# A change to a kernel

A Trainium2 kernel in raw Bass. Each change is traced through the code before it is run; then its result is given, and at the end why.

## The inputs

From the reference program:

~~~python
kernel_name = 'mk_conv_preact_d4_conv_nchw16_r2_c6fa05'
~~~

The reference program's inputs, by name, type and shape:

~~~text
x: float32 [8, 16, 112, 112]
L0_conv_w_qkv: float32 [48, 16]
L0_conv_w_proj: float32 [16, 16]
L0_conv_b_proj: float32 [16]
L0_conv_rel_pos_h: float32 [7, 1]
L0_conv_rel_pos_w: float32 [7, 1]
L1_conv_weight: float32 [16, 144]
L2_conv_W: float32 [4, 4, 48, 48, 3, 3]
L2_conv_b: float32 [4, 4, 48]
L3_conv_weight_int8: float32 [16, 16, 3, 3]
L3_conv_scale_weight: float32 [16]
L3_conv_bias: float32 [16]
~~~

## The kernel

This version passes the check below. Parts that the changes do not touch are left out, as marked.

~~~python
import numpy as np
import concourse.bass as bass
from concourse import mybir
from contextlib import ExitStack
FP32 = mybir.dt.float32
BF16 = mybir.dt.bfloat16
ALU = mybir.AluOpType
ACT = mybir.ActivationFunctionType
AX = mybir.AxisListType
B, CH, H, W = 8, 16, 112, 112
PW = 4
WPX = PW * PW
BLK = 7
BROWS = H // BLK
BP = BLK * CH
WROWS = BROWS // PW
CHUNK = PW * W
NWIN = W // PW
SUBS = 4
SW = NWIN // SUBS
G = H // 2
HG = G // 2
XP = W + 2
EPS = 1e-5
COLS, ROWS = 4, 4
PARTS = {("C", 0): (0, G // 4, G // 2, 3 * G // 4, G), ("I", 0): (0, G // 4, G // 2, 3 * G // 4, G), (3, 1): (0, G // 2, G)}
CONV_BANKS = 4
RIGHT, UP, DOWN = 0, 1, 2
def cell_outs(col, row):
    if col == COLS - 1:
        return [RIGHT] if row == ROWS - 1 else [DOWN]
    return {0: [RIGHT, DOWN], ROWS - 1: [RIGHT, UP]}.get(row, [RIGHT, UP, DOWN])
def cell_inputs(col, row):
    if col == 0:
        return [], [0]
    return [0, 1], ([2] if 0 < row < ROWS - 1 else [])
CELLS = [(c, r) for c in range(COLS) for r in range(ROWS)]
SLOTS = 4
def x_step(n_out):
    return {3: 2, 2: 2, 1: 4}[n_out]
def period(n_out):
    return {3: 4, 2: 2, 1: 4}[n_out]
def turns(n_out):
    return {3: 3, 2: 1, 1: 1}[n_out]
def strip_rows(n_out):
    return {3: 14, 2: 8, 1: 14}[n_out]
def slot_place(n_out, turn, slot):
    x, which = divmod(turn + slot, n_out)
    return turn + x, which
def passes(n_out, pair, single):
    xs = x_step(n_out)
    got = [("pair", x) for x in range(-1, xs + 1)] if pair else []
    return got + ([("single", x) for x in range(-1, xs + 1, 2)] if single else [])
def n_outs(n):
    return len(cell_outs(*CELLS[n])) if n >= 0 else 1
def w_width(n):
    return 32 * x_step(n_outs(n)) * n_outs(n)
def cell_passes(n):
    col, row = CELLS[n]
    return passes(len(cell_outs(col, row)), *cell_inputs(col, row))
W_SIZES = [len(cell_passes(n)) * w_width(n) for n in range(len(CELLS))]
W_FIRST = np.cumsum([0] + W_SIZES).tolist()
CONV1_PASSES = passes(1, [], [0])
def out_place(col, row, out):
    if out == RIGHT:
        return (row, 0)
    if out == UP:
        return (row - 1, 1)
    return (3, 1) if row == 2 and col > 0 else ("C", 0)
CONV1_CELL = 14
STRIPS = []
for _n in range(len(CELLS)):
    STRIPS += [(_n, g, q) for g in range(0, G, strip_rows(n_outs(_n))) for q in range(turns(n_outs(_n)))]
NS = len(STRIPS)
N1 = G // strip_rows(1)
LAST = len(CELLS) - 1
CELL_END = [1 + max(k for k, x in enumerate(STRIPS) if x[0] == n) for n in range(len(CELLS))]
CELL_START = [0] + CELL_END[:-1]
VEC_FIRST, VEC_LAST = 0, 3
VEC_START, VEC_END = CELL_START[VEC_FIRST], CELL_END[VEC_LAST]
NV = VEC_END - VEC_START
ADDED_BASE = 4
def bank_of(k):
    return (k - CELL_START[LAST] if k >= CELL_START[LAST] else k) % CONV_BANKS
def bank_before(k):
    earlier = [j for j in range(k) if bank_of(j) == bank_of(k)]
    return earlier[-1] if earlier else None
def strip_time():
    t, out = 0, []
    for s, g, q in STRIPS:
        if (s, g, q) == (CONV1_CELL, 0, 0):
            t += len(CONV1_PASSES) * G * W // 4
        out.append(t)
        t += len(cell_passes(s)) * strip_rows(n_outs(s)) * W // period(n_outs(s))
    return out, t
STRIP_T, IMAGE_T = strip_time()
NSUB = WROWS * SUBS
SUB0, SUB_DT = 0.183, 0.0318
def side_table(rows):
    rows = sorted(rows)
    table, k = [], 0
    for t in STRIP_T:
        upto = [r for r in rows if r[0] * IMAGE_T <= t]
        table.append(rows[k:len(upto)])
        k = len(upto)
    assert k == len(rows)
    return table
def _at(k):
    return STRIP_T[k] / IMAGE_T - 1e-6
def _between_groups(t):
    return min(_at(k) for k, x in enumerate(STRIPS) if x[2] == 0 and _at(k) >= t)
def _sub_t(j):
    return SUB0 + SUB_DT * j
PE_SIDE = side_table(
    [(_at(CELL_START[4] + 1), 0, "mean0", 0), (_at(CELL_START[4] + 2), 0, "var0", 0)]
    + [(_between_groups(_sub_t(SUBS * k) - 0.040), 1, "qkv", k) for k in range(WROWS)]
    + [(_between_groups(_sub_t(SUBS * k + SUBS - 1) + 0.075), 2, "proj", k) for k in range(WROWS)]
    + [(0.765, 3, "mean1", 0), (0.775, 3, "var1", 0)])
ACT_SIDE = side_table(
    [(_sub_t(SUBS * k) - 0.060, 0, "norm", k) for k in range(WROWS)]
    + [(_between_groups(_sub_t(SUBS * k) - 0.040) + 0.005, 1, "qkv", k) for k in range(WROWS)]
    + [(_sub_t(j) + 0.021, 2, "exp", j) for j in range(NSUB)])
def conv_block(nc, x, wqkv, wproj, bproj, rel_bias, w1, wc, bc, w3, sw3, b3, g_blk, g_pair, g_own, ident, out):
    ctx = ExitStack()
    with ctx:
        def sb(name, shape, dt=FP32):
            return ctx.enter_context(nc.sbuf_tensor(name, shape, dt))
        def sem(name):
            return ctx.enter_context(nc.semaphore(name))
        x1_dram = nc.dram_tensor("x1_scratch", [CH, H, W], FP32, kind="Internal").ap()
        x3_dram = nc.dram_tensor("x3_scratch", [B, 2 * CH, G * W], FP32, kind="Internal").ap()
        prm_dram = nc.dram_tensor("prm_scratch", [3, B * 2 * CH], FP32, kind="Internal").ap()
        P = [sb(f"pair{r}", [128, G, XP]) for r in range(ROWS)]
        C = sb("single", [128, G, XP])
        XR = sb("stream", [64, G, W])
        X2, X1 = XR[0:32], XR[32:64]
        w_conv = [sb(f"w_cells{k}", [128, max(W_SIZES)]) for k in range(2)]
        w_c1 = sb("w_conv1", [128, len(CONV1_PASSES) * 128])
        b_cell = sb("b_cells", [128, 3 * len(CELLS)])
        wq_sb = sb("w_qkv_sb", [BP, 3, BP])
        wp_sb = sb("w_proj_sb", [BP, BP])
        bp_sb = sb("b_proj_sb", [BP, 1])
        relb = sb("rel_bias_sb", [BP, WPX * WPX])
        gb = sb("g_blk_sb", [BP, BP])
        gp = sb("g_pair_sb", [BP, 64])
        go = sb("g_own_sb", [64, 64])
        zero_row = sb("zero_row", [CH, XP])
        minus_half = sb("minus_half", [128, B])
        X = sb("x_block", [BP, BROWS * W])
        QKV = sb("qkv", [BP, 2, 3, CHUNK])
        E = sb("scores", [BP, 2, SW, WPX * WPX])
        mx = sb("score_max", [BP, SW * WPX])
        den = sb("softmax_sum", [BP, SW * WPX])
        num = sb("weighted_sum", [BP, SW * WPX])
        att = sb("att", [BP, 2, CHUNK])
        st0 = sb("stats0", [BP, WROWS, 6])
        st2 = sb("stats2", [64, 4 * N1, 6])
        mv0 = sb("meanvar0", [BP, 2])
        mv1 = sb("meanvar1", [BP, 2])
        mv2 = sb("meanvar2", [64, 2])
        cur3 = sb("meanvar3", [32, 4])
        all3 = sb("meanvar3_all", [32, 4, B])
        nm0 = sb("norm0", [BP, 4])
        nm1 = sb("norm1", [64, 4])
        nm2 = sb("norm2", [64, 4])
        nm3 = sb("norm3", [32, 4, B])
        dev1 = sb("deviation1", [BP, 1])
        ext = sb("extremes", [32, 2, B])
        prmF = sb("prm_last", [128, 2, 2])
        scF = sb("scale_last", [128, 8])
        swF = sb("sw_last", [128, 2])
        conv_bank = [ctx.enter_context(nc.psum_tensor(f"conv_bank{k}", [128, 512], FP32))
                     for k in range(CONV_BANKS)]
        side_ps = ctx.enter_context(nc.psum_tensor("side_banks", [128, 3, 512], FP32))
        stat_ps = ctx.enter_context(nc.psum_tensor("stat_bank", [128, 512], FP32))
        relw = E[:, 0, 0, :]
        STAT = stat_ps[:, CHUNK:512]
        first_E = [E[:, 0], E[:, 1]] + [
            P[1][:].rearrange("p g x -> p (g x)")[0:BP, h * SW * WPX * WPX:(h + 1) * SW * WPX * WPX]
            .rearrange("p (w a) -> p w a", w=SW) for h in range(2)]
        eye = w_conv[1][0:BP, 0:BP]
        first_max = [mx, num]
        def row_max(m):
            return m[:].unsqueeze(2).to_broadcast([BP, SW * WPX, WPX])
        def first_sum(kind, j):
            return conv_bank[2 * (kind == "num") + j % 2][0:BP, 0:SW * WPX]
        flat = [t[:].rearrange("p g x -> p (g x)") for t in (*P, C)]
        XF = [flat[t][:, 0:G * W] for t in range(2)]
        VF = flat[2]
        Q = [flat[3].bitcast(BF16)[:, t * G * XP:(t + 1) * G * XP].rearrange("p (g x) -> p g x", g=G)
             for t in range(2)]
        QH = [flat[4].bitcast(BF16)[:, t * G * XP:(t + 1) * G * XP].rearrange("p (g x) -> p g x", g=G)
# ... lines 193 to 232 left out
        x3_stored = sem("x3_stored")
        halo = {(t, g): [sem(f"halo_{t}_{g}_{h}") for h in range(len(PARTS.get((t, g), (0, G))) - 1)]
                for t, g in [(r, g) for r in range(ROWS) for g in range(2)] + [("C", 0), ("I", 0)]}
        amax_ready = sem("amax_ready")
# ... lines 237 to 254 left out
        reads = {}
        for s in range(-1, len(CELLS)):
            if s <= 0:
                filled["in", s] = ("I", 0), n_batches["I", 0]
                n_batches["I", 0] += 1
                keys = [("I", 0)]
            else:
                pair, single = cell_inputs(*CELLS[s])
                keys = [(CELLS[s][1], g) for g in pair] + [("C", 0)] * len(single)
            reads[s] = [(k, n_batches[k] - 1) for k in keys]
            if 0 <= s < LAST:
                for o in cell_outs(*CELLS[s]):
                    key = out_place(*CELLS[s], o)
                    filled[s, o] = key, n_batches[key]
                    n_batches[key] += 1
        def part_rows(key, h):
            return PARTS.get(key, (0, G))[h:h + 2]
        def edges(key, h):
            lo, hi = part_rows(key, h)
            return [(0, 0)] * (lo == 0) + [(G - 1, 16)] * (hi == G)
        def halo_dmas(key, h):
            n = len(edges(key, h))
            return {"C": 5, "I": 5 + 2 * n, 0: 2 + n}.get(key[0], 2)
        def halo_value(i, key, batch, h):
            return (i * n_batches[key] + (batch + 1)) * halo_dmas(key, h) * 16
        def tensor_of(key):
            return {"C": C, "I": P[0]}.get(key[0]) or P[key[0]]
        def wait_relu(eng, i, k):
            eng.wait_ge(relu_done, i * NS + k + 1)
            if VEC_START <= k < VEC_END:
                if eng is nc.sync:
                    eng.sem_inc(sp_held, 1)
                eng.wait_ge(vec_relu_done, i * NV + k - VEC_START + 1)
        def wait_strip(eng, i, k):
            n, g, turn = STRIPS[k]
            eng.wait_ge(conv_done, i * NS + k - turn + turns(n_outs(n)))
            for key, batch in reads[n] if n < LAST and turn == 0 else []:
                if tensor_of(key) in [tensor_of(filled[n, o][0]) for o in cell_outs(*CELLS[n])]:
                    for h in range(1, len(halo[key])):
                        if g <= part_rows(key, h)[0] - 1 < g + strip_rows(n_outs(n)):
                            eng.wait_ge(halo[key][h], halo_value(i, key, batch, h))
        def slot_operands(k, slot):
            n, g, turn = STRIPS[k]
            outs, ng = cell_outs(*CELLS[n]), strip_rows(n_outs(n))
            x, which = slot_place(len(outs), turn, slot)
            at = slice(32 * slot, 32 * slot + 32)
            src = conv_bank[bank_of(k)][at, 0:ng * W // period(len(outs))].rearrange("p (g j) -> p g j", g=ng)
            if n == LAST:
                dst = src
            else:
                key = filled[n, outs[which]][0]
                dst = pixels(tensor_of(key), 32 * key[1], 32 * key[1] + 32, g, n, x)
            b = 3 * n + outs[which]
            return dst, src, b_cell[at, b:b + 1]
        def pixels(T, lo, hi, g, s, x):
            step = period(n_outs(s))
            return T[lo:hi, g:g + strip_rows(n_outs(s)), 1 + x:1 + x + W - step + 1:step]
        block = ctx.enter_context(nc.Block())
        @block.sync
        def _(sp):
            def load_x(i):
                sp.dma_start(X[:],
                             x[i].rearrange("c (k r) w -> k c (r w)", k=BLK)).then_inc(x_in, 16)
            def store_x1(i):
                sp.wait_ge(x1_ready, (i + 1) * WROWS)
                if not (isinstance(i, int) and i == 0):
                    sp.wait_ge(x1_in, i * 2 * 16)
                sp.dma_start(x1_dram.rearrange("c (k r) w -> k c (r w)", k=BLK),
                             X[:]).then_inc(x1_stored, 16)
            def fetch_x1(i):
                if not (isinstance(i, int) and i == 0):
                    sp.wait_ge(moved, i)
                    sp.sem_inc(sp_held, 1)
                sp.wait_ge(x1_stored, (i + 1) * 16)
                for r in range(2):
                    sp.dma_start(X1[r * CH:(r + 1) * CH],
                                 x1_dram.rearrange("c (g r) w -> c g r w", r=2)[:, :, r, :]
                                 ).then_inc(x1_in, 16)
            def send_halos(key, h):
                T = tensor_of(key)
                own = 32 * key[1]
                lo, hi = part_rows(key, h)
                top, bot = max(lo, 1), min(hi, G - 1)
                s = halo[key][h]
                if key[0] not in ("C", "I"):
                    at = 64 + own
                    sp.dma_start(T[at:at + 16, top:hi, :], T[own + 16:own + 32, top - 1:hi - 1, :]).then_inc(s, 16)
                    sp.dma_start(T[at + 16:at + 32, lo:bot, :], T[own:own + 16, lo + 1:bot + 1, :]).then_inc(s, 16)
                    for g, p in edges(key, h) if key[0] == 0 else []:
                        sp.dma_start(T[at + p:at + p + 16, g, :], zero_row[:]).then_inc(s, 16)
                    return
                sp.dma_start(T[32:48, top:hi, :], T[16:32, top - 1:hi - 1, :]).then_inc(s, 16)
                sp.dma_start(T[48:64, lo:bot, :], T[0:16, lo + 1:bot + 1, :]).then_inc(s, 16)
                sp.dma_start(T[64:96, lo:hi, 0:XP - 1], T[0:32, lo:hi, 1:XP]).then_inc(s, 16)
                sp.dma_start(T[96:112, top:hi, 0:XP - 1], T[16:32, top - 1:hi - 1, 1:XP]).then_inc(s, 16)
                sp.dma_start(T[112:128, lo:bot, 0:XP - 1], T[0:16, lo + 1:bot + 1, 1:XP]).then_inc(s, 16)
                for g, p in edges(key, h) if key[0] == "I" else []:
                    for at in (32 + p, 96 + p):
                        sp.dma_start(T[at:at + 16, g, :], zero_row[:]).then_inc(s, 16)
            def load_w(n):
                sp.dma_start(w_conv[n % 2][:, 0:W_SIZES[n]], wc[:, W_FIRST[n]:W_FIRST[n + 1]]).then_inc(w_in[n % 2], 16)
            def input_halos(i, s):
                for h in range(4):
                    sp.wait_ge(c_ready, i * 8 + 4 * (s + 1) + h + 1)
                    send_halos(("I", 0), h)
            def main(i, side, ahead):
                for n, (col, row) in enumerate(CELLS):
                    keys = [filled[n, o][0] for o in reversed(cell_outs(col, row))] if n < LAST else []
                    for end in range(G // 4, G + 1, G // 4):
                        parts = [(key, h) for key in keys for h in range(len(halo[key]))
                                 if part_rows(key, h)[1] == end]
                        if parts:
                            rows = min(end + 1, G)
                            strips = -(-rows // strip_rows(n_outs(n))) * turns(n_outs(n))
                            wait_relu(sp, i, CELL_START[n] + strips - 1)
                        for key, h in parts:
# ... lines 371 to 375 left out
                    if n == CONV1_CELL - 2 and side is not None:
                        input_halos(side, -1)
                        if ahead is not None:
                            load_x(ahead)
                    if n + 2 < len(CELLS) or side is not None:
                        sp.wait_ge(conv_done, i * NS + CELL_END[n])
                        load_w((n + 2) % len(CELLS))
                    if n == CONV1_CELL and side is not None:
                        input_halos(side, 0)
                sp.wait_ge(added, ADDED_BASE + (i + 1) * N1)
                sp.dma_start(x3_dram[i], X2.rearrange("p g w -> p (g w)")).then_inc(x3_stored, 16)
            load_x(0)
            for dst, src in ((gb[:], g_blk), (wq_sb[:], wqkv), (relb[:], rel_bias[0].partition_broadcast(BP)),
                             (relw, rel_bias[1].partition_broadcast(BP)), (wp_sb[:], wproj),
                             (bp_sb[:], bproj), (gp[:], g_pair), (go[:], g_own), (w_c1[:], w1), (b_cell[:], bc),
                             (swF[:, 0:1], sw3), (swF[:, 1:2], b3), (eye, ident)):
                sp.dma_start(dst, src).then_inc(consts_in, 16)
            store_x1(0)
            fetch_x1(0)
# ... lines 395 to 409 left out
            sp.wait_ge(amax_ready, 1)
            for k, src in enumerate((nm3[:, 2, :], nm3[:, 3, :], ext[:, 0, :])):
                sp.dma_start(prm_dram[k].rearrange("(p b) -> p b", p=32), src).then_inc(prm_out, 16)
            sp.wait_ge(prm_out, 48)
            sp.dma_start(amaxF, prm_dram[2].partition_broadcast(128)).then_inc(prm_in, 16)
# ... lines 415 to 419 left out
            for t in range(2):
                for h in range(2):
                    sp.wait_ge(q_ready, t * N1 + (HG // 14 + 1 if h == 0 else N1))
                    lo, hi = h * HG, (h + 1) * HG
                    top, bot = max(lo, 1), min(hi, G - 1)
                    for o in range(0, 128, 32):
                        sp.dma_start(QH[t][o:o + 16, top:hi, :], Q[t][o + 16:o + 32, top - 1:hi - 1, :]
                                     ).then_inc(q_halo[t][h], 16)
                        sp.dma_start(QH[t][o + 16:o + 32, lo:bot, :], Q[t][o:o + 16, lo + 1:bot + 1, :]
# ... lines 429 to 441 left out
        def _(pool):
            pool.memset(minus_half[:], -0.5).then_inc(half_set, 1)
            pool.wait_ge(half_set, 1)
            def clear(ap, counted, n):
                if n:
                    pool.wait_ge(counted, n)
                pool.memset(ap, 0.0).then_inc(counted, 1)
                return n + 1
            def rstd(i, k, nm, n):
                p = nm.shape[0]
                s = norm_sems[k]
                pool.wait_ge(s["base_ready"], i + 1)
                nc.gpsimd.tensor_tensor(nm[:, 2], nm[:, 1], minus_half[0:p, 0:n],
                                        ALU.pow).then_inc(s["rstd_done"], 1)
            rstd(0, 0, nm0[:].rearrange("p (k n) -> p k n", n=1), 1)
            n = 0
            for T in (P[0], P[2], P[3], C, P[1]):
                if T is P[1]:
                    for j in range(NSUB):
                        ea = first_E[j % 4].rearrange("p w (a b) -> p (w a) b", a=WPX)
                        pool.wait_ge(*((scores_ready, j) if j else (zeroed, n)))
                        pool.wait_ge(first_max_ready, j + 1)
                        nc.gpsimd.tensor_tensor(ea, ea, row_max(first_max[j % 2]), ALU.subtract).then_inc(scores_ready, 1)
                    pool.wait_ge(first_num_done, NSUB)
                n = clear(T[:, :, 0:XP:XP - 1], zeroed, n)
                for lo in ((64, 96) if T is not C else (32, 96)):
                    for g in (0, G - 1):
                        n = clear(T[lo:lo + 32, g, 1:XP - 1], zeroed, n)
            n = clear(zero_row[:], zeroed, n)
            pool.wait_ge(zeroed, n)
            rstd(0, 1, nm1[:].rearrange("p (k n) -> p k n", n=1), 1)
            rstd(0, 2, nm2[:].rearrange("p (k n) -> p k n", n=1), 1)
            with pool.Fori(0, B - 1) as b:
                rstd(b + 1, 0, nm0[:].rearrange("p (k n) -> p k n", n=1), 1)
                rstd(b + 1, 1, nm1[:].rearrange("p (k n) -> p k n", n=1), 1)
                rstd(b + 1, 2, nm2[:].rearrange("p (k n) -> p k n", n=1), 1)
            pool.wait_ge(conv_done, B * NS)
            n = 0
            for t in range(2):
                for T in (Q[t], QH[t]):
                    n = clear(T[:, :, 0:XP:XP - 1], q_zeroed, n)
                for g in (0, G - 1):
                    n = clear(QH[t][:, g, 1:XP - 1], q_zeroed, n)
            pool.wait_ge(q_zeroed, n)
            rstd(0, 3, nm3[:], B)
        @block.scalar
        def _(act):
            def side_step(i, kind, k):
# ... lines 490 to 495 left out
                elif kind == "qkv":
                    act.wait_ge(qkv_done, i * WROWS + k + 1)
                    act.wait_ge(att_ready, i * NSUB + SUBS * max(k - 1, 0))
                    nc.scalar.activation(QKV[:, k % 2], side_ps[0:BP, :, 0:CHUNK], ACT.Copy
                                         ).then_inc(qkv_ready, 1)
                else:
                    act.wait_ge(scores_ready, i * NSUB + k + 1)
                    e = first_E[k % 4] if isinstance(i, int) else E[:, k % 2]
                    nc.scalar.activation(e, e, ACT.Exp).then_inc(exp_done, 1)
            def conv_input(i, s, parts=(0, 1, 2, 3)):
                k, nm = (1, nm1) if s < 0 else (2, nm2)
                if 0 in parts:
                    act.wait_ge(norm_sems[k]["norm_ready"], i + 1)
                    if s < 0:
                        act.wait_ge(x1_in, (i + 1) * 32)
                edges = [0, *(q * G // 4 + 1 for q in (1, 2, 3)), G]
                for lo, hi in [(edges[q], edges[q + 1]) for q in parts]:
                    nc.scalar.activation(P[0][0:32, lo:hi, 1:W + 1], X1[:, lo:hi, :], ACT.Identity,
                                         bias=nm[32:64, 3:4], scale=nm[32:64, 2:3]).then_inc(c_ready, 1)
            def main(i, side):
                for k, (n, g, turn) in enumerate(STRIPS):
                    if side is not None:
                        for _, _, kind, j in ACT_SIDE[k]:
# ... lines 519 to 523 left out
                    wait_strip(act, i, k)
                    for slot in range(SLOTS // 2 if VEC_START <= k < VEC_END else SLOTS):
                        dst, src, bias = slot_operands(k, slot)
                        done = nc.scalar.activation(dst, src, ACT.Relu, bias=bias)
                    done.then_inc(relu_done, 1)
            act.wait_ge(consts_in, N_CONST * 16)
            side_step(0, "norm", 0)
# ... lines 531 to 550 left out
                                         ).then_inc(v_ready, 1)
            for s in range(28):
                act.wait_ge(conv3_done, s + 1)
                ps = conv_bank[s % CONV_BANKS][:, 0:4 * W]
                nc.scalar.activation(ps, ps, ACT.Identity, bias=swF[:, 1:2], scale=scF[:, 6:7]).then_inc(scaled, 1)
        @block.tensor
        def _(pe):
            def mean_step(i, k, mv, gmat, p, n=1):
                s = norm_sems[k]
                pe.wait_ge(s["meanvar_ready"], i + 1)
                nc.tensor.matmul(STAT[0:p, 0:n], gmat, mv[:, 0:n], start=True, stop=True).then_inc(s["mean_done"], 1)
            def var_step(i, k, mv, gmat, p, n=1):
                s = norm_sems[k]
                pe.wait_ge(s["spread_ready"], i + 1)
                nc.tensor.matmul(STAT[0:p, 0:2 * n], gmat, mv[:, 0:2 * n], start=True, stop=True
                                 ).then_inc(s["var_done"], 1)
            def side_step(i, kind, k):
                if kind == "mean0":
                    mean_step(i, 0, mv0, gb[:], BP)
                elif kind == "var0":
                    var_step(i, 0, mv0, gb[:], BP)
                elif kind == "mean1":
                    mean_step(i, 1, mv1, gb[:], BP)
                elif kind == "var1":
                    var_step(i, 1, mv1, gp[:], 64)
                elif kind == "qkv":
                    pe.wait_ge(xn_ready, i * WROWS + k + 1)
                    pe.wait_ge(qkv_ready, i * WROWS + k)
                    rhs = att[:, k % 2, :].rearrange("p (i w j) -> p w i j", i=PW, j=PW)
                    for o in range(3):
                        done = nc.tensor.matmul(side_ps[0:BP, o, 0:CHUNK], wq_sb[:, o, :], rhs, start=True, stop=True)
                    done.then_inc(qkv_done, 1)
                else:
                    pe.wait_ge(att_ready, i * NSUB + SUBS * (k + 1))
                    pe.wait_ge(x1_ready, i * WROWS + k)
                    rhs = att[:, k % 2, :].rearrange("p (w i j) -> p i w j", i=PW, j=PW)
                    nc.tensor.matmul(stat_ps[0:BP, 0:CHUNK], wp_sb[:], rhs, start=True, stop=True
                                     ).then_inc(proj_done, 1)
            def conv_strip(s, g, turn, ps, T_of, w):
                todo = CONV1_PASSES if s < 0 else cell_passes(s)
                for q, (kind, x) in enumerate(todo):
                    m = q * w_width(s) + 32 * turn
                    rhs = pixels(T_of(kind), 0, 128, g, s, turn + x)
                    done = nc.tensor.matmul(ps[:, 0:strip_rows(n_outs(s)) * W // period(n_outs(s))],
                                            w[:, m:m + 32 * SLOTS], rhs, start=q == 0, stop=q == len(todo) - 1)
                return done
            def wait_rows(i, s, g):
                ng = strip_rows(n_outs(s))
                for key, batch in reads[s]:
                    for h in range(len(halo[key])):
                        if g <= part_rows(key, h)[0] < g + ng:
                            pe.wait_ge(halo[key][h], halo_value(i, key, batch, h))
            def conv1(i):
                pe.wait_ge(qkv_ready, (i + 1) * WROWS)
                for n in range(N1):
                    wait_rows(i, -1, 14 * n)
                    if n >= 3:
                        pe.wait_ge(added1, i * N1 + n - 2)
                    conv_strip(-1, 14 * n, 0, side_ps[:, n % 3, :], lambda kind: P[0], w_c1).then_inc(conv1_done, 1)
            def norm2(i):
                mean_step(i, 2, mv2[32:64], go[32:64, :], 64)
                var_step(i, 2, mv2[32:64], go[32:64, :], 64)
            def main(i, side):
                for k, (s, g, turn) in enumerate(STRIPS):
                    if side is not None:
                        for _, _, kind, j in PE_SIDE[k]:
                            side_step(side, kind, j)
                        if k == CELL_START[CONV1_CELL]:
                            conv1(side)
                        if k == CELL_END[CONV1_CELL] - 1:
                            norm2(side)
                    if turn == 0:
                        wait_rows(i, s, g)
                    if k == CELL_START[s]:
                        pe.wait_ge(w_in[s % 2], (i * 8 + s // 2 + 1) * 16)
                    if k >= CONV_BANKS:
                        wait_relu(pe, i, bank_before(k))
                    else:
                        pe.wait_ge(added, ADDED_BASE + i * N1 - N1 + k + 1)
                    conv_strip(s, g, turn, conv_bank[bank_of(k)],
                               lambda kind: P[0] if s == 0 else C if kind == "single" else P[CELLS[s][1]],
                               w_conv[s % 2]).then_inc(conv_done, 1)
            pe.wait_ge(consts_in, N_CONST * 16)
            def first_sums(kind, j, done_sem):
                e = first_E[j % 4].rearrange("p w (a b) -> p (w a) b", b=WPX)
                for b in range(WPX):
                    done = nc.tensor.matmul(first_sum(kind, j), eye, e[:, :, b], start=b == 0, stop=b == WPX - 1)
                done.then_inc(done_sem, 1)
            side_step(0, "mean0", 0)
            side_step(0, "var0", 0)
            side_step(0, "qkv", 0)
            def first_den(j):
                pe.wait_ge(exp_done, j + 1)
                if j >= 2:
                    pe.wait_ge(att_ready, j - 1)
                first_sums("den", j, first_den_done)
# ... lines 647 to 673 left out
            for s in range(28):
# ... lines 675 to 679 left out
                for q in range(6):
                    T, dx = (Q, QH)[q // 3][t], q % 3
                    done = nc.tensor.matmul(conv_bank[s % CONV_BANKS][:, 0:4 * W], w3b[:, q * 128:(q + 1) * 128],
                                            T[:, g:g + 4, dx:dx + W], start=q == 0, stop=q == 5)
                done.then_inc(conv3_done, 1)
        @block.vector
        def _(dve):
            class Chain:
                def __init__(self, s, per_image):
                    self.s, self.per, self.n, self.i = s, per_image, 0, 0
                def start(self, i):
                    self.i, self.n = i, 0
                def inc(self, ins):
                    self.n += 1
                    return ins.then_inc(self.s, 1)
                def wait(self):
                    dve.wait_ge(self.s, self.i * self.per + self.n)
                def hold(self):
                    self.wait()
                    dve.sem_inc(held, 1)
                def end(self):
                    assert self.n == self.per, self.n
# ... lines 702 to 705 left out
            def norm(i, k, ch, mv, dev, nm, n=1, base=0):
# ... lines 707 to 712 left out
                ch.wait()
                nc.vector.tensor_tensor(mv[:, n:2 * n], mv[:, n:2 * n], dev, ALU.add).then_inc(s["spread_ready"], 1)
                dve.wait_ge(s["var_done"], i + 1)
                ch.inc(nc.vector.tensor_copy(nm[:, 0:n], STAT[0:po, 0:n]))
                nc.vector.tensor_scalar(nm[:, n:2 * n], STAT[0:po, n:2 * n], EPS, None, ALU.add
                                        ).then_inc(s["base_ready"], 1)
                dve.wait_ge(s["rstd_done"], i + 1)
# ... lines 720 to 722 left out
            def block_stats(k, mv, ch):
                for c in range(WROWS):
                    chunk_stats(ch, c)
                aggregate(k, mv, ch)
            def chunk_stats(ch, c):
                ch.inc(nc.vector.bn_stats(st0[:, c, :], X[:, c * CHUNK:(c + 1) * CHUNK]))
            def aggregate(k, mv, ch):
                ch.hold()
                nc.vector.bn_aggr(mv[:], st0[:].rearrange("p c k -> p (c k)")).then_inc(norm_sems[k]["meanvar_ready"], 1)
            def products(i, j, side, e):
                k, s = divmod(j, SUBS)
                if s == 0:
                    dve.wait_ge(qkv_ready, i * WROWS + k + 1)
                lo, hi = s * SW * WPX, (s + 1) * SW * WPX
                shape = [BP, SW, WPX, WPX]
                q = QKV[:, k % 2, 0, lo:hi].rearrange("p (w a) -> p w a", a=WPX).unsqueeze(3).to_broadcast(shape)
                key = QKV[:, k % 2, 1, lo:hi].rearrange("p (w a) -> p w a", a=WPX).unsqueeze(2).to_broadcast(shape)
                e4 = e.rearrange("p w (a b) -> p w a b", a=WPX)
                side.inc(nc.vector.tensor_tensor(e4, q, key, ALU.mult))
                side.wait()
                side.inc(nc.vector.tensor_tensor(e, e, relb[:].unsqueeze(1).to_broadcast([BP, SW, WPX * WPX]), ALU.add))
                side.wait()
            def scores(i, j):
                e = E[:, j % 2]
                ea = e.rearrange("p w (a b) -> p (w a) b", a=WPX)
                products(i, j, side, e)
                dve.wait_ge(scores_ready, i * NSUB + j)
                side.inc(nc.vector.tensor_reduce(mx[:], ea, AX.X, ALU.max))
                side.wait()
                nc.vector.tensor_tensor(ea, ea, row_max(mx), ALU.subtract).then_inc(scores_ready, 1)
            def weigh(i, j):
                k, s = divmod(j, SUBS)
                lo, hi = s * SW * WPX, (s + 1) * SW * WPX
                e = E[:, j % 2]
                ea = e.rearrange("p w (a b) -> p (w a) b", a=WPX)
                e4 = e.rearrange("p w (a b) -> p w a b", a=WPX)
                v = QKV[:, k % 2, 2, lo:hi].rearrange("p (w a) -> p w a", a=WPX).unsqueeze(2).to_broadcast([BP, SW, WPX, WPX])
                dve.wait_ge(att_ready, i * NSUB + j)
                dve.wait_ge(exp_done, i * NSUB + j + 1)
                side.inc(nc.vector.tensor_reduce(den[:], ea, AX.X, ALU.add))
                side.wait()
                side.inc(nc.vector.tensor_tensor(e4, e4, v, ALU.mult))
                side.inc(nc.vector.reciprocal(den[:], den[:]))
                side.wait()
                side.inc(nc.vector.tensor_reduce(num[:], ea, AX.X, ALU.add))
                if s == 0:
                    dve.wait_ge(proj_done, i * WROWS + max(k - 1, 0))
                side.wait()
                nc.vector.tensor_tensor(att[:, k % 2, lo:hi], num[:], den[:], ALU.mult).then_inc(att_ready, 1)
            def residual(i, k):
                dve.wait_ge(proj_done, i * WROWS + k + 1)
                xc = X[:, k * CHUNK:(k + 1) * CHUNK]
                nc.vector.scalar_tensor_tensor(xc, stat_ps[0:BP, 0:CHUNK], bp_sb[:, 0:1], xc, ALU.add, ALU.add
                                               ).then_inc(x1_ready, 1)
            def add_strip(ps, xv, g, done_sem):
                for xo in range(4):
                    src = ps[32 * xo:32 * xo + 32, 0:14 * W // 4].rearrange("p (g j) -> p g j", g=14)
                    done = nc.vector.tensor_tensor(xv[:, g:g + 14, xo:W:4], src, xv[:, g:g + 14, xo:W:4], ALU.add)
                done.then_inc(done_sem, 1)
            def stream_stats(ch, xv, st, n):
                rows = xv.rearrange("p g w -> p (g w)")
                size = 14 * W // 4
                for c in range(4):
                    lo = (4 * n + c) * size
                    ch.inc(nc.vector.bn_stats(st[:, 4 * n + c, :], rows[:, lo:lo + size]))
            def empty_banks(i, first, end):
                for k in range(first, end):
                    wait_strip(dve, i, k)
                    for slot in range(SLOTS // 2, SLOTS):
                        dst, src, bias = slot_operands(k, slot)
                        done = nc.vector.tensor_scalar(dst, src, bias, 0.0, ALU.add, ALU.max)
                    done.then_inc(vec_relu_done, 1)
            def first_scores(j):
                products(0, j, first, first_E[j % 4])
                if j >= 2:
                    dve.wait_ge(scores_ready, j - 1)
                nc.vector.tensor_reduce(first_max[j % 2][:], first_E[j % 4].rearrange("p w (a b) -> p (w a) b", a=WPX),
                                        AX.X, ALU.max).then_inc(first_max_ready, 1)
            def first_weigh(j):
                k, s = divmod(j, SUBS)
                lo, hi = s * SW * WPX, (s + 1) * SW * WPX
                e4 = first_E[j % 4].rearrange("p w (a b) -> p w a b", a=WPX)
                v = QKV[:, k % 2, 2, lo:hi].rearrange("p (w a) -> p w a", a=WPX).unsqueeze(2).to_broadcast([BP, SW, WPX, WPX])
                dve.wait_ge(first_den_done, j + 1)
                nc.vector.tensor_tensor(e4, e4, v, ALU.mult).then_inc(first_weighted, 1)
            def first_divide(j):
                k, s = divmod(j, SUBS)
                lo, hi = s * SW * WPX, (s + 1) * SW * WPX
                if j:
                    dve.wait_ge(att_ready, j)
                first.inc(nc.vector.reciprocal(den[:], first_sum("den", j)))
                if s == 0 and k > 1:
                    dve.wait_ge(proj_done, k - 1)
                dve.wait_ge(first_num_done, j + 1)
                first.wait()
                nc.vector.tensor_tensor(att[:, k % 2, lo:hi], first_sum("num", j), den[:], ALU.mult).then_inc(att_ready, 1)
            def first_attention():
                first.start(0)
                dve.wait_ge(x_in, 16)
                block_stats(0, mv0, first)
# ... lines 823 to 885 left out
            def move_stream(i):
                dve.wait_ge(x3_stored, (i + 1) * 16)
                nc.vector.tensor_copy(X2, X1).then_inc(moved, 1)
            def main(i, side_image, finished):
                if side_image is not None:
                    attention(side_image, i, finished)
                else:
                    empty_banks(i, VEC_START, VEC_END)
                    finish(finished)
                    move_stream(finished)
                dve.wait_ge(moved, i + 1)
                for n in range(N1):
                    k = CELL_START[LAST] + n
                    dve.wait_ge(relu_done, i * NS + k + 1)
                    add_strip(conv_bank[bank_of(k)], X2, 14 * n, added)
            dve.sem_inc(added, ADDED_BASE)
            dve.wait_ge(consts_in, N_CONST * 16)
            nc.vector.tensor_tensor(relb[:], relb[:], relw, ALU.add).then_inc(relb_ready, 1)
            dve.wait_ge(relb_ready, 1)
            first_attention()
# ... lines 906 to 922 left out
            for k in range(2):
                last.inc(nc.vector.tensor_tensor(ext[:, k, :], ext[:, k, :], shift3, ALU.add))
            last.wait()
            nc.vector.scalar_tensor_tensor(ext[:, 0, :], ext[:, 1, :], -1.0, ext[:, 0, :], ALU.mult, ALU.max
# ... lines 927 to 943 left out
            for t in range(2):
                for c in range(N1):
# ... lines 946 to 949 left out
                    nc.vector.tensor_scalar(Q[t][:, 14 * c:14 * (c + 1), 1:W + 1], v.rearrange("p (g w) -> p g w", w=W),
                                            ROUND, ROUND, ALU.add, ALU.subtract).then_inc(q_ready, 1)
            for s in range(28):
                t, g = s // 14, 4 * (s % 14)
                xc = XF[t][:, g * W:(g + 4) * W]
                dve.wait_ge(scaled, s + 1)
                nc.vector.tensor_tensor(xc, conv_bank[s % CONV_BANKS][:, 0:4 * W], xc, ALU.add).then_inc(summed, 1)
N_CONST = 13
N_ZERO = 5 * 5 + 1
N_QZERO = 8
ROUND = 1.5 * 2.0 ** 23
SIDE_CHAIN = 2 * (WROWS + 3) + NSUB * 7 + 4 * N1 + 3
MAIN_CHAIN = 4 * N1 + 4
def _stationary(w, outs, chans, xs, kind, xo):
    n_out = len(outs)
    lhs = np.zeros((128, 32 * xs * n_out), w.dtype)
    for blk in range(8):
        if kind == "pair":
            half, grp, s, sh = blk // 4, blk // 2 % 2, blk % 2, 0
        else:
            sh, half, s, grp = blk // 4, blk // 2 % 2, blk % 2, 0
        ri = (-1, 2)[s] if half else s
        xi = xo + sh
        ch = 16 * chans[grp]
        for xq in range(xs):
            kx = xi - xq + 1
            if not 0 <= kx < 3 or xi > xs:
                continue
            for q, o in enumerate(outs):
                for ro in range(2):
                    ky = ri - ro + 1
                    if 0 <= ky < 3:
                        m = 32 * (xq * n_out + q) + 16 * ro
                        lhs[16 * blk:16 * blk + 16, m:m + 16] = w[16 * o:16 * o + 16, ch:ch + 16, ky, kx].T
    return lhs
def _arrays(a):
    f = np.float32
    x = a["x"]
    wqkv = np.zeros((BP, 3, BP), f)
    wproj = np.zeros((BP, BP), f)
    for k in range(BLK):
        s = slice(k * CH, (k + 1) * CH)
        for o in range(3):
            wqkv[s, o, s] = a["L0_conv_w_qkv"][o * CH:(o + 1) * CH].T
        wproj[s, s] = a["L0_conv_w_proj"].T
    grid = np.stack(np.meshgrid(np.arange(PW), np.arange(PW), indexing="ij")).reshape(2, -1)
    idx = grid[:, :, None] - grid[:, None, :] + (PW - 1)
    rel = np.stack([a["L0_conv_rel_pos_h"][idx[0].ravel(), 0], a["L0_conv_rel_pos_w"][idx[1].ravel(), 0]])
    w1 = a["L1_conv_weight"].reshape(CH, CH, 3, 3)
    w1s = np.stack([_stationary(w1, [0], [0, 0], 4, kind, xo) for kind, xo in CONV1_PASSES], 1).reshape(128, -1)
    wc = []
    for n, (col, row) in enumerate(CELLS):
        outs = cell_outs(col, row)
        pair, single = cell_inputs(col, row)
        xs = x_step(len(outs))
        for kind, xo in cell_passes(n):
            chans = pair if kind == "pair" else single * 2
            wc.append(_stationary(a["L2_conv_W"][col, row], outs, chans, xs, kind, xo))
    bc = np.tile(a["L2_conv_b"].reshape(len(CELLS) * 3, CH).T, (2 * SLOTS, 1))
    w3 = np.zeros((128, 6, 128), f)
    w8 = a["L3_conv_weight_int8"]
    for q in range(6):
        half, kx = q // 3, q % 3
        for m in range(4):
            for s in range(2):
                ri = (-1, 2)[s] if half else s
                for ro in range(2):
                    if 0 <= ri - ro + 1 < 3:
                        w3[m * 32 + 16 * s:m * 32 + 16 * s + 16, q, m * 32 + 16 * ro:m * 32 + 16 * ro + 16] = (
                            w8[:, :, ri - ro + 1, kx].T)
    group = np.arange(CH) // 2
    same = (group[:, None] == group[None, :]).astype(f)
    g_blk = np.tile(same, (BLK, BLK)) / (2 * BLK)
    g_pair = np.tile(same, (BLK, 4)) / (2 * BLK)
    g_own = np.kron(np.ones((2, 1)), np.tile(same, (2, 4))) / 4
    return {
        "x": x, "wqkv": wqkv, "wproj": wproj, "bproj": np.tile(a["L0_conv_b_proj"], BLK)[:, None],
        "rel_bias": rel, "w1": w1s, "wc": np.concatenate(wc, 1), "bc": bc, "w3": w3.reshape(128, -1),
        "sw3": np.tile(a["L3_conv_scale_weight"], 8)[:, None], "b3": np.tile(a["L3_conv_bias"], 8)[:, None],
        "g_blk": g_blk.astype(f), "g_pair": g_pair.astype(f), "g_own": g_own.astype(f),
        "ident": np.eye(BP, dtype=f),
    }
def kernel(**inputs):
    import concourse.bacc as _bacc
    from concourse.bass_utils import run_bass_kernel_spmd as _run
    nc = _bacc.Bacc("TRN2", target_bir_lowering=False, num_devices=1)
    arrays = {f"in_{n}": np.ascontiguousarray(v) for n, v in
              _arrays({n: np.asarray(v) for n, v in inputs.items()}).items()}
    args = [nc.dram_tensor(n, v.shape, mybir.dt.from_np(v.dtype), kind="ExternalInput").ap()
            for n, v in arrays.items()]
    args.append(nc.dram_tensor("out_dram", (B, CH, H, W), FP32, kind="ExternalOutput").ap())
    conv_block(nc, *args)
    r = _run(nc, [arrays], core_ids=[0])
    return r.results[0]["out_dram"]
~~~

## The check

Each version is built for the chip and then run in the instruction-level simulator with its race detector on. The run must end, and the outputs must be finite and agree with the reference within bounds. A version can fail by a data race, a semaphore race, a deadlock, NaN or inf, wrong values, a read of memory that it has not written, or a refusal by the build. The simulator fills memory that was never written with NaN and refuses most reads of bytes that still belong to an earlier tile.

## Change 1, to the kernel above

~~~diff
--- before.py
+++ after.py
@@ -37,7 +37,7 @@
 CELLS = [(c, r) for c in range(COLS) for r in range(ROWS)]
 SLOTS = 4
 def x_step(n_out):
-    return {3: 2, 2: 2, 1: 4}[n_out]
+    return {3: 2, 2: 2, 1: 1}[n_out]
 def period(n_out):
     return {3: 4, 2: 2, 1: 4}[n_out]
 def turns(n_out):
@@ -46,7 +46,13 @@
     return {3: 14, 2: 8, 1: 14}[n_out]
 def slot_place(n_out, turn, slot):
     x, which = divmod(turn + slot, n_out)
-    return turn + x, which
+    return turn + x * x_pitch(n_out), which
+def x_pitch(n_out):
+    return W // SLOTS if n_out == 1 else 1
+def col_tiles(n_out):
+    return SLOTS if n_out == 1 else 1
+def pixel_step(n_out):
+    return 1 if n_out == 1 else period(n_out)
 def passes(n_out, pair, single):
     xs = x_step(n_out)
     got = [("pair", x) for x in range(-1, xs + 1)] if pair else []
@@ -135,7 +141,7 @@
         XR = sb("stream", [64, G, W])
         X2, X1 = XR[0:32], XR[32:64]
         w_conv = [sb(f"w_cells{k}", [128, max(W_SIZES)]) for k in range(2)]
-        w_c1 = sb("w_conv1", [128, len(CONV1_PASSES) * 128])
+        w_c1 = sb("w_conv1", [128, len(CONV1_PASSES) * w_width(-1)])
         b_cell = sb("b_cells", [128, 3 * len(CELLS)])
         wq_sb = sb("w_qkv_sb", [BP, 3, BP])
         wp_sb = sb("w_proj_sb", [BP, BP])
@@ -307,8 +313,9 @@
             b = 3 * n + outs[which]
             return dst, src, b_cell[at, b:b + 1]
         def pixels(T, lo, hi, g, s, x):
-            step = period(n_outs(s))
-            return T[lo:hi, g:g + strip_rows(n_outs(s)), 1 + x:1 + x + W - step + 1:step]
+            step = pixel_step(n_outs(s))
+            n = W // period(n_outs(s))
+            return T[lo:hi, g:g + strip_rows(n_outs(s)), 1 + x:1 + x + (n - 1) * step + 1:step]
         block = ctx.enter_context(nc.Block())
         @block.sync
         def _(sp):
@@ -590,9 +597,12 @@
                 todo = CONV1_PASSES if s < 0 else cell_passes(s)
                 for q, (kind, x) in enumerate(todo):
                     m = q * w_width(s) + 32 * turn
-                    rhs = pixels(T_of(kind), 0, 128, g, s, turn + x)
-                    done = nc.tensor.matmul(ps[:, 0:strip_rows(n_outs(s)) * W // period(n_outs(s))],
-                                            w[:, m:m + 32 * SLOTS], rhs, start=q == 0, stop=q == len(todo) - 1)
+                    tiles = col_tiles(n_outs(s))
+                    cols = 32 * SLOTS // tiles
+                    for c in range(tiles):
+                        rhs = pixels(T_of(kind), 0, 128, g, s, turn + x + c * x_pitch(n_outs(s)))
+                        done = nc.tensor.matmul(ps[c * cols:(c + 1) * cols, 0:strip_rows(n_outs(s)) * W // period(n_outs(s))],
+                                                w[:, m:m + cols], rhs, start=q == 0, stop=q == len(todo) - 1)
                 return done
             def wait_rows(i, s, g):
                 ng = strip_rows(n_outs(s))
@@ -777,7 +787,8 @@
             def add_strip(ps, xv, g, done_sem):
                 for xo in range(4):
                     src = ps[32 * xo:32 * xo + 32, 0:14 * W // 4].rearrange("p (g j) -> p g j", g=14)
-                    done = nc.vector.tensor_tensor(xv[:, g:g + 14, xo:W:4], src, xv[:, g:g + 14, xo:W:4], ALU.add)
+                    own = xv[:, g:g + 14, xo * x_pitch(1):(xo + 1) * x_pitch(1)]
+                    done = nc.vector.tensor_tensor(own, src, own, ALU.add)
                 done.then_inc(done_sem, 1)
             def stream_stats(ch, xv, st, n):
                 rows = xv.rearrange("p g w -> p (g w)")
@@ -996,7 +1007,7 @@
     idx = grid[:, :, None] - grid[:, None, :] + (PW - 1)
     rel = np.stack([a["L0_conv_rel_pos_h"][idx[0].ravel(), 0], a["L0_conv_rel_pos_w"][idx[1].ravel(), 0]])
     w1 = a["L1_conv_weight"].reshape(CH, CH, 3, 3)
-    w1s = np.stack([_stationary(w1, [0], [0, 0], 4, kind, xo) for kind, xo in CONV1_PASSES], 1).reshape(128, -1)
+    w1s = np.stack([_stationary(w1, [0], [0, 0], x_step(1), kind, xo) for kind, xo in CONV1_PASSES], 1).reshape(128, -1)
     wc = []
     for n, (col, row) in enumerate(CELLS):
         outs = cell_outs(col, row)
~~~

### Trace

1. Hunks in order.
 - `x_step`: one-output cells (12 to 15, and conv1 at s = -1) go from 4 to 1. This feeds `passes`, `w_width`, `W_SIZES`, `W_FIRST`, `CONV1_PASSES` and `strip_time`.
 - `slot_place` and the new `x_pitch`, `col_tiles`, `pixel_step`: slot to column mapping.
 - `w_c1`: its width.
 - `pixels`: step and count for all cells.
 - `conv_strip`: four matmuls of 32 output partitions per pass for one-output cells.
 - `add_strip`: contiguous 28-column blocks of X1/X2.
 - `w1s`: host weights for conv1.

2. Weights. For n_out = 1, `passes` gives pair x = -1, 0, 1 and single x = -1, 1. `w_width` is 32·1·1 = 32.
 `_stationary` with xs = 1 has xq = 0 and kx = xi + 1, so pair passes give kx 0, 1, 2. Single x = -1 gives kx 0, 1. Single x = 1 gives kx 2, and xi = 2 is dropped by `xi > xs`.
 Conv1 has 2 passes, so `w_c1` is 64 wide and `w1s` reshapes to (128, 64). `max(W_SIZES)` stays 6·192 = 1152 from the three-output cells. Sizes agree. Whether left-out lines reuse `w_c1` cannot be seen.

3. Do the multi-output cells keep their pixels? With n_out 2: step 2, n = 56, end 1+x+111; the old end was 1+x+112-2+1, the same. With n_out 3: step 4, n = 28, end 1+x+109, the same. `col_tiles` is 1, so cols = 128 and the matmul is as before.

4. One-output reads. Tile c = 3, x = 1 starts at 1+1+84 = 86 and ends at 114 = XP, in bounds. Tile c = 0, x = -1 starts at 0.
 The single pass x = 1 reads column 113 of partitions 64 to 127, which the shifted DMAs (`0:XP - 1`) do not write. Their weights there are zero; is the data finite? `clear(T[:, :, 0:XP:XP - 1], ...)` zeroes columns 0 and 113 on all partitions. Not a NaN source.

5. Column tiles in PSUM. Outputs start at partitions 0, 32, 64, 96 with N = 14·28 = 392 fp32, inside a bank. Each has `start=q == 0`. The Trainium skill states that `first_mm` clears bits over the bank times the quadrants written, and that groups in different quadrants are independent; it also allows different column tiles in one bank at once. The four groups do not disturb each other. The completion increment sits on the last matmul issued, and matmuls complete in program order.

6. Evacuation. Slot s places 28 columns at 1 + 28s, and src is (14, 28). `add_strip` uses columns 28·xo to 28·xo + 28. Both match tile c's columns, so the arithmetic agrees.

7. What else reads `passes`? `strip_time` does: `t += len(cell_passes(s)) * strip_rows(n_outs(s)) * W // period(n_outs(s))`. The side tables are placed by fractions of IMAGE_T, so they move.
 Column 0: 7·896 + 12·784·2 + 7·896 = 31360. Columns 1 and 2: 81536 each, so column 3 starts at 194432.
 Column 3 before: 9408 + 14112 + 14112 + 9408, plus conv1 at 4704, is 51744; IMAGE_T was 246176.
 Column 3 after: 4704 + 7840 + 7840 + 4704, plus conv1 at 3136, is 28224; IMAGE_T is 222656.
 Early strips therefore keep T but gain a larger fraction. Strip indices: cell 0 has 0 to 6, cell 1 has 7 to 18, cell 2 has 19 to 30, cell 3 has 31 to 37, cell 4 starts at 38.

8. Does the order of PE side steps survive? `mean0` is pinned at strip 39 and `var0` at strip 40. `qkv` 0 is at `_between_groups(_sub_t(0) - 0.040)`, the first strip with turn 0 and `_at` ≥ 0.143.
 Before: strip 39 is 33152/246176 = 0.1347, strip 40 is 34944/246176 = 0.1419, strip 41 is 36736/246176 = 0.1492. So qkv 0 fell on strip 41, after var0.
 After: strip 38 is 31360/222656 = 0.1408, strip 39 is 33152/222656 = 0.1489. So qkv 0 now falls on strip 39. The tie with mean0 sorts by the second field, giving mean0, qkv 0, and then var0 only at strip 40.

9. Can qkv 0 pass before var0? It does `pe.wait_ge(xn_ready, i * WROWS + k + 1)` and reads `att`, the normalised chunk of the side image. In `norm`, DVE does `dve.wait_ge(s["var_done"], i + 1)` before `base_ready`, then waits on `rstd_done`; only after that can the scale exist. `var_done` for index 0 is raised only by `var_step`, which PE issues after qkv 0 in its own stream. The xn_ready increment itself is in left-out lines (the "norm" branch of ACT's `side_step`), but its count is per image and chunk, and the normalised chunk needs the scale. PE waits for what PE has yet to issue.

10. Does ACT have a second cycle? ACT's norm 0 is at 0.183 - 0.060 = 0.123. Before: 0.123·246176 = 30280, first strip with T at or above that is 37 (30464). After: 0.123·222656 = 27387, first is 25088 + 3·896 = 27776, strip 34.
 If that step waits for the norm as its name suggests, ACT stops before the ReLU of strip 34. PE at strip 38 does `wait_relu(pe, i, bank_before(k))`; `bank_before(38)` is 34, so PE stops before mean0 at strip 39, which the norm needs. Before the change ACT stopped at strip 37, and PE's strips 38 and 39 needed only ReLUs 34 and 35, so it reached var0. This closes a cycle even earlier in PE's stream than step 9, though through a left-out wait.

11. Do the table asserts stop the build? The latest row is 0.775, below the last strip at 221480/222656, so `assert k == len(rows)` holds and `_between_groups` always finds a strip. No refusal there.

12. Weighing. The geometry, weights, PSUM tiling and bounds close. The shifted timetable puts qkv 0 ahead of var0 on the in-order PE stream, and norm 0 ahead of ReLU 34 on ACT. Each is an order fixed in the instruction streams, independent of timing, in the first main pass that carries a side image. The forecast is that PE, ACT and DVE wait on each other before any output is written. A left-out alias of `w_c1` is the main residual uncertainty.

Verdict before the run: it deadlocks (chance of passing: 5 in 100).

### Result

The version deadlocked.

~~~text
DeadlockException: Deadlock detected!
simulate(): machine quiescent with 13 timeline(s) still parked — deadlock:
  Core 0: ACT waits for DVE, DVE waits for PE, PE waits for ACT.
  The program has branches, so an instruction said to be still to come may never run.
  Core 0: ACT is stuck at I-8993 (FusedRegOps, just before kernel.py:501): norm_ready0 (Sem126) is 1 and must be >= 2. DVE I-7281 (TensorScalarPtr, kernel.py:731) would add 1, but comes 6 instructions after I-7271, where DVE is stuck; 1 more instruction would add to it.
  Core 0: DVE is stuck at I-7271 (TensorTensor, kernel.py:720): mean_done0 (Sem121) is 1 and must be >= 2. PE I-4438 (Matmult, kernel.py:5
~~~

## Trying a fix

Step 10 found it. ACT waits at `norm_ready0` (1, needs 2), DVE at `mean_done0` (1, needs 2), so PE never reached `mean0`; step 9's `var0` order is not reached. A repair must give `strip_time` its old scale: the side fractions presuppose 246176.

~~~diff
--- before.py
+++ after.py
@@ -92,11 +92,14 @@
     earlier = [j for j in range(k) if bank_of(j) == bank_of(k)]
     return earlier[-1] if earlier else None
+def timed_passes(n_out, pair, single):
+    xs = x_step(n_out) * col_tiles(n_out)
+    return (xs + 2) * bool(pair) + (xs // 2 + 1) * bool(single)
 def strip_time():
     t, out = 0, []
     for s, g, q in STRIPS:
         if (s, g, q) == (CONV1_CELL, 0, 0):
-            t += len(CONV1_PASSES) * G * W // 4
+            t += timed_passes(1, [], [0]) * G * W // 4
         out.append(t)
-        t += len(cell_passes(s)) * strip_rows(n_outs(s)) * W // period(n_outs(s))
+        t += timed_passes(n_outs(s), *cell_inputs(*CELLS[s])) * strip_rows(n_outs(s)) * W // period(n_outs(s))
     return out, t
 STRIP_T, IMAGE_T = strip_time()
~~~

`timed_passes` counts 6 pair and 3 single passes for one-output cells, 4 and 2 for the rest, and 3 for conv1. IMAGE_T is again 246176, so every side step returns to its old strip: ACT's norm 0 to 37, PE's `qkv` 0 to 41 after `var0`. The column tiles stay. The main risk is a fault in cells 12 to 15, which the deadlock hid, or a left-out use of `w_c1`; the printed geometry closes. Chance of passing: 88 in 100.

The patched version passed the check.

The pass confirms that the old strip order of the side steps ends the deadlock, and that column 3 runs to correct outputs; the patched version was not run on a chip. The patch cures the fault and keeps the column tiles, but the clock counts nominal passes, not those issued. "must give `strip_time` its old scale" is too strong: rescaled fractions, such as `SUB0`, could also restore the order.

## Why change 1 failed

The rule comes from the code and the message: a wait must not precede, on its in-order engine, work that its own producer needs. The Trainium skill gives ACT a strict FIFO and matmuls program order, so a chip would hang too (not run). Before the change norm 0 stood at strip 37, and PE needed only ReLUs 34 and 35 to issue `mean0` and `var0`.

The trace in hindsight. The forecast was right, and step 10 decided it.

Step 9 named a second cycle, qkv 0 at strip 39 ahead of `var0` at strip 40. It was not the one met, because PE never issued the side image's `mean0`. The patched version lacks it too: with the old total, qkv 0 is back on strip 41, after `var0`.

Step 10 rested on the left-out "norm" branch, and the result settles that ACT waits there on `norm_ready0`. Step 9 also leaned on that branch, for `xn_ready`. The patched version's pass settles the doubt about a left-out use of `w_c1`, for this check.

To carry over. When a change alters pass counts that also feed a cost model placing side work by fractions of a total, recompute the total and, on every in-order engine, recheck each moved wait against the work that its producer needs; here pinned steps and bank reuse carried that need.
